# A change to a kernel

A Trainium2 kernel in raw Bass. Each change is traced through the code before it is run; then its result is given, and at the end why.

## The inputs

The reference program's inputs, by name, type and shape:

~~~text
x: float32 [4, 512, 256]
ctx_1024: float32 [4, 512, 256]
g_xattn: float32 [2]
g_ffn: float32 [2]
L0_ffn_gate_w: float32 [32, 256]
L0_ffn_expert_gate: float32 [32, 128, 256]
L0_ffn_expert_up: float32 [32, 128, 256]
L0_ffn_expert_down: float32 [32, 256, 128]
L0_ffn_shared_gate_w: float32 [128, 256]
L0_ffn_shared_up_w: float32 [128, 256]
L0_ffn_shared_down_w: float32 [256, 128]
L1_xattn_w_sim: float32 [768]
L1_xattn_b_sim: float32 [1]
L1_xattn_W_qv: float32 [1024, 256]
L1_xattn_b_qv: float32 [256]
L1_ffn_gate_w: float32 [8, 256]
L1_ffn_gate_bias: float32 [8]
L1_ffn_w1: float32 [8, 256, 256]
L1_ffn_w3: float32 [8, 256, 256]
L1_ffn_w2: float32 [8, 256, 256]
L1_ffn_sw1: float32 [512, 256]
L1_ffn_sw3: float32 [512, 256]
L1_ffn_sw2: float32 [256, 512]
~~~

## The kernel

This version passes the check below. Parts that the changes do not touch are left out, as marked.

~~~python
from contextlib import ExitStack
import concourse.bass as bass
from concourse import mybir
P = 128
BATCH, SEQ, DIM = 4, 512, 256
TOKENS = BATCH * SEQ
TILES = TOKENS // P
TPB = SEQ // P
CH = DIM // P
HEADS, HD = 16, 16
PAIRS = HEADS // 2
BAND = 64
WIN = P + 2 * BAND
# ... lines 14 to 21 left out
FF = 128
UNITS = TILES * PAIRS
WCOLS = 2 * CH * FF + DIM
E0, TOP0, GROUPS0, TOPG0 = 32, 8, 8, 4
E1, TOP1 = 8, 2
SH0, SH1 = 1, 4
SLOTS = P
# ... lines 29 to 34 stand in the diff
ACT = mybir.ActivationFunctionType
AX_X = mybir.AxisListType.X
F32 = mybir.dt.float32
# ... lines 38 to 42 left out
RMAX = bass.bass_isa.ReduceOp.max
RADD = bass.bass_isa.ReduceOp.add
def f32(ap):
    return ap.bitcast(F32)
def late(t, n):
    return not isinstance(t, int) or t >= n
def gated_xattn_moe_kernel(nc, x_in, kt_in, v_in, ctx_in, ctxt_in, consts_in, gates_in, rw0_in, w0_in,
                           wsim_in, w1row_in, bsim_in, wqv_in, bqv_in, rw1_in, rbias1_in, w1_in, out):
    ctx = ExitStack()
    with ctx:
        def sb(name, shape, dt, scope=ctx):
            return scope.enter_context(nc.sbuf_tensor(name, shape, dt))
        def sem(name):
            return ctx.enter_context(nc.semaphore(name))
        bank = [ctx.enter_context(nc.psum_tensor(f"bank{i}", [P, 512], F32)) for i in range(8)]
# ... lines 58 to 63 left out
        tg = sb("tg", [P, 4], F32)
# ... lines 65 to 70 left out
        ybuf = [nc.dram_tensor(f"slot_rows{L}", (BLOCKS[L] * SLOTS, DIM), F32).ap() for L in range(2)]
# ... lines 72 to 86 left out
        pth = sb("pth", [P, 4, 2, WIN], F16, a0)
        ptl = sb("ptl", [P, 4, 2, WIN], F16, a0)
# ... lines 89 to 92 left out
        xn = sb("xn", [P, TILES, DIM], F32)
# ... lines 94 to 97 left out
        iota_col = sb("iota_col", [P, BLOCKS[0], 8], F16)
# ... lines 99 to 101 left out
        before = sb("before", [P, P], BF16)
        ones = sb("ones", [P, P], BF16)
        slot_of = sb("slot_of", [P, TILES, 8], U32)
        ysum = band_f32[:, 0:2 * DIM].rearrange("p (a d) -> p a d", a=2)
        rt = ExitStack()
# ... lines 107 to 110 left out
        xgt = sb("xgt", [P, 3, CH * P], F32, rt)
        ssil = sb("ssil", [P, 2, P], F32, rt)
# ... lines 113 to 120 stand in the diff
        sil = sb("sil", [P, 2, 512], F32, rt)
        hid = sb("hid", [P, 2, 512], F32, rt)
# ... lines 123 to 150 left out
        lgt = sb("lgt", [E0, 2, SEQ], F32, rt)
# ... lines 152 to 160 left out
        rsum = sb("rsum", [P, TILES], F32, rt)
        rrec = sb("rrec", [P, TILES], F32, rt)
# ... lines 163 to 199 stand in the diff
        rd1 = sb("rd1", [P, TPB], F32, a1)
        msim = sb("msim", [P, TPB], F32, a1)
# ... lines 202 to 204 left out
        eb = sb("eb", [P, TPB], F32, a1)
        ebs = sb("ebs", [P, 1], F32, a1)
        ebt = sb("ebt", [P, 1], F32, a1)
        ebr = sb("ebr", [P, 1], F32, a1)
        batt = sb("batt", [P, TPB], F32, a1)
# ... lines 210 to 220 left out
        s_ln = [sem(f"ln_stats{i}") for i in range(4)]
        s_lnp = [sem(f"ln_rsqrt{i}") for i in range(4)]
# ... lines 223 to 225 left out
        s_kst0 = s_yst = [sem(f"stored{g}_") for g in range(4)]
# ... lines 227 to 282 left out
        class Moe:
            def __init__(self, n):
                self.n = {k: n * v for k, v in LEFT.items()}
                self.rs = sem(f"route_step{n}")
                self.wload = [sem(f"w_loaded_{i}_{n}") for i in range(2)]
# ... lines 288 to 317 left out
                self.bexp = own["bexp"]
                self.brow = own["brow"]
# ... lines 320 to 336 stand in the diff
        TURN_BANKS = (0, 1, 4, 5)
        S_TURN = (0, 1, 3, 5, 6, 7, 8, 9)
# ... lines 339 to 343 left out
        def bank_free(pe, t, turn):
            tt, before = (t, turn - 4) if turn >= 4 else (t - 1, turn + 6)
            if isinstance(tt, int) and (tt < 0 or (tt + 1 >= TILES and before in Q_TURN)):
                return
            if before in Q_TURN:
                pe.wait_ge(s_qst, 2 * (tt + 1) + Q_TURN.index(before) + 1)
            else:
                pe.wait_ge(s_p, 8 * tt + S_TURN.index(before) + 1)
        def q_transpose(pe, t, h, par, to):
            pe.wait_ge(s_ql, t + 1)
            for j in range(4):
                src = f32(qn[:, par, 4 * h + j].rearrange("p a b -> p (a b)"))
                mm = pe.transpose(to[:, j * P:(j + 1) * P], src, ident)
            mm.then_inc(s_tq, 1)
        def attention_tensor(pe):
# ... lines 359 to 361 left out
            def step(t, k, par, last):
                u = 8 * t + k
                if not last:
# ... lines 365 to 378 left out
                    for hh in range(2):
                        ks = kst[:, k, 128 * t:128 * t + WIN] if isinstance(t, int) else kst[:, k, bass.ds(128 * t, WIN)]
                        mm = pe.matmul(sp[:, hh * WIN:(hh + 1) * WIN], qm[:, par, hh, k, :], ks,
# ... lines 382 to 386 left out
                if late(u, 3) and not (isinstance(u, int) and u - 3 >= UNITS):
# ... lines 388 to 390 left out
                    for hh in range(2):
                        for kb in range(2):
                            mm = pe.transpose(bank[2 + (k + 1) % 2][:, hh * WIN + kb * P:hh * WIN + kb * P + P],
                                              prob[:, (k + 1) % 4, hh, kb * P:(kb + 1) * P], ident)
                    mm.then_inc(s_pt, 1)
                if late(u, 5):
                    kk = (k - 5) % PAIRS
                    tt = t if k >= 5 else t - 1
# ... lines 399 to 656 left out
        def ln_stats(dve, n, b):
            if n == 0:
                dve.wait_ge(s_x[b], 16)
            for t in range(TPB * b, TPB * b + TPB):
                op = nc.vector.bn_stats(stats[:, t, :], x[:, t, :])
            op.then_inc(s_ln[n], 1)
            dve.wait_ge(s_ln[n], 2 * b + 1)
            for t in range(TPB * b, TPB * b + TPB):
                op = nc.vector.bn_aggr(meanvar[:, t, :], stats[:, t, :])
            op.then_inc(s_ln[n], 1)
        def ln_rsqrt(pool, n, b):
            ts = slice(TPB * b, TPB * b + TPB)
            pool.wait_ge(s_ln[n], 2 * b + 2)
            nc.gpsimd.tensor_scalar(varp[:, ts], meanvar[:, ts, 1], EPS, None, ALU.add).then_inc(s_lnp[n], 1)
            pool.wait_ge(s_lnp[n], 2 * b + 1)
            nc.gpsimd.tensor_tensor(rstd[:, ts], varp[:, ts], minus_half[:, :], ALU.pow).then_inc(s_lnp[n], 1)
        def ln_norm(dve, n, b, ready):
            dve.wait_ge(s_lnp[n], 2 * b + 2)
            for t in range(TPB * b, TPB * b + TPB):
                op = nc.vector.tensor_scalar(xn[:, t, :], x[:, t, :], meanvar[:, t, 0:1], rstd[:, t:t + 1],
                                             ALU.subtract, ALU.mult)
            op.then_inc(ready, 1)
        X_BANKS = ((0, 2), (1, 3), (6, 7), (6, 7))
# ... lines 680 to 1056 left out
        def sparse_vector(dve, L, m):
            first, blocks, halves = FIRST[L], BLOCKS[L], 1 + L
# ... lines 1059 to 1087 left out
        def moe_pool(pool, L, m, nb):
# ... lines 1089 to 1113 left out
            for v in range(min(8, 4 * nb)):
# ... lines 1115 to 1117 left out
                nc.gpsimd.tensor_tensor(hidl[:, v % 2], hid[:, v % 2], f32(hidh[:, v % 2]), ALU.subtract).then_inc(m.hl, 1)
            if nb > 3:
                low(3, 1)
        def sparse_pool(pool, L, m):
            pool.wait_ge(m.rows, m.n["rows"] + 16 * (BATCH + 1))
            pool.wait_ge(m.idx, m.n["idx"] + 1)
            first = FIRST[L]
            for i in range(BLOCKS[L]):
                if i >= XG_RING:
                    pool.wait_ge(s_sye, first + i - XG_RING + 1)
                nc.gpsimd.indirect_dma_start(
                    xg[:, (first + i) % XG_RING, 0:ROW[L]], None, rows[L],
                    bass.IndirectOffsetOnAxis(gather_idx[:, i:i + 1], 0)).then_inc(s_xg[(first + i) % XG_RING], 16)
        def y_slots_stored(pool, L, m):
# ... lines 1132 to 1156 stand in the diff
        def moe_sync(sp, L, m, nb, w_in):
            def load(e):
                if e >= 2:
                    sp.wait_ge(m.wlo, m.n["wlo"] + e - 1)
# ... lines 1161 to 1165 left out
            for b in range(BATCH):
                ts = slice(TPB * b, TPB * b + TPB)
                sp.wait_ge(m.xn, m.n["xn"] + b + 1)
                sp.dma_start(by_token[:, ts, 0:DIM], xn[:, ts, :]).then_inc(m.rows, 16)
# ... lines 1170 to 1180 left out
        def sparse_sync(sp, L, m, w_in):
            sp.wait_ge(m.exp, m.n["exp"] + 1)
            halves = 1 + L
            for e in range((E0, E1)[L] - W_RING // halves):
                sp.wait_ge(s_sy, sp.value_load(freed[0:1, e:e + 1], min_val=UNITS + 1, max_val=UNITS + FIRST[L] + halves * BLOCKS[L]))
# ... lines 1186 to 1269 left out
        def route0_vector(dve, m):
            link = Chain(dve, m.rs)
            sg = sc[:, :, :].rearrange("p t (g k) -> p t g k", g=GROUPS0)
            def first():
# ... lines 1274 to 1308 left out
        def route1_vector(dve, m):
            link = Chain(dve, m.rs)
            def first():
# ... lines 1312 to 1314 left out
            def softmax():
                dve.wait_ge(m.ra, m.n["ra"] + 1)
                link(nc.vector.tensor_reduce(rsum[:, :], rep[:, :, 0:E1], AX_X, ALU.add))
                link(nc.vector.reciprocal(rrec[:, :], rsum[:, :]))
                link(nc.vector.tensor_tensor(sc[:, :, 0:E1], rep[:, :, 0:E1], over_experts(rrec[:, :], E1), ALU.mult))
                link(nc.vector.tensor_tensor(gs[:, :, :], sc[:, :, 0:E1],
                                             rbias[:, :].unsqueeze(1).broadcast_to([P, TILES, E1]), ALU.add))
            sort, mark = mark_largest(link, TOP1)
# ... lines 1323 to 1327 left out
            def weights():
                link(nc.vector.tensor_tensor(selw[:, :, 0:E1], cmp[:, :, :], sc[:, :, 0:E1], ALU.mult))
                nc.vector.tensor_scalar(cw[:, :, 0:E1], selw[:, :, 0:E1], tg[:, 3:4], None, ALU.mult).then_inc(m.cw, 1)
            def hots(tiles):
                one_hots(dve, m, 1, tiles)
            def indices():
                gather_lists(dve, m, link, 1)
            return first, (softmax, sort, marked), (ranked, weights, hots, indices)
# ... lines 1336 to 1351 stand in the diff
        def parameters_a1(sp):
# ... lines 1353 to 1542 stand in the diff
                    dve.wait_ge(A["msim"], b)
                for j in range(TPB):
                    if 4 * b + j:
                        dve.wait_ge(A["r"], 4 * b + j)
                    nc.vector.tensor_tensor_reduce(out=junk[:, :], in0=xn[:, TPB * b + j, :], in1=w1row[:, :], scale=1.0,
# ... lines 1548 to 1568 stand in the diff
                if b:
                    dve.wait_ge(A["eb"], b)
# ... lines 1571 to 1583 stand in the diff
                dve.wait_ge(A["ebt"], b + 1)
# ... lines 1585 to 1595 stand in the diff
                dve.wait_ge(A["hbc"], b + 1)
                for c in range(CH):
# ... lines 1598 to 1708 stand in the diff
            def row_sum(b):
                pool.wait_ge(A["eb"], b + 1)
# ... lines 1711 to 1759 stand in the diff
                if s >= 1:
                    sp.wait_ge(s_klo, s)
# ... lines 1762 to 1783 left out
            sp.dma_start(gates[:, :], gates_in.broadcast_to([P, 4])).then_inc(s_gates, 16)
# ... lines 1785 to 1795 left out
            for L, (nb, w_in) in enumerate(((SH0, w0_in), (SH1, w1_in))):
                m = moe[L]
                if L == 0:
                    sp.wait_ge(s_xa, 2 * TILES)
                    sp.wait_ge(s_pv, UNITS)
                    sp.dma_start(rraw[:, :, :], rw0_in).then_inc(m.rload, 16)
                else:
                    sp.wait_ge(A["o"], TILES)
# ... lines 1804 to 1810 stand in the diff
                sp.wait_ge(s_yadd, TILES + TPB * (b + 1))
                sp.dma_start(out[:, b * TPB:(b + 1) * TPB, :], x[:, b * TPB:(b + 1) * TPB, :]).then_inc(s_out, 16)
            sp.wait_ge(s_out, 16 * BATCH)
        @block.tensor
        def _(pe):
            attention_tensor(pe)
            moe_tensor(pe, 0, moe[0], SH0)
            sparse_tensor(pe, 0, moe[0])
            tensor_a1(pe)
            moe_tensor(pe, 1, moe[1], SH1)
            sparse_tensor(pe, 1, moe[1])
        @block.scalar
        def _(act):
            attention_scalar(act)
            moe_scalar(act, 0, moe[0], SH0, route0_scalar)
            sparse_scalar(act, 0, moe[0])
            for r in range(Y_RING):
                act.wait_ge(s_yst[r], 64 + 16 * len(range(r, PFIRST[0] + PAIRED[0], Y_RING)))
            scalar_a1(act)
            moe_scalar(act, 1, moe[1], SH1, route1_scalar)
            sparse_scalar(act, 1, moe[1])
        @block.vector
        def _(dve):
            attention_vector(dve)
# ... lines 1835 to 1850 stand in the diff
            moe_pool(pool, 0, moe[0], SH0)
            sparse_pool(pool, 0, moe[0])
            y_slots_stored(pool, 0, moe[0])
            pool_a1(pool)
            moe_pool(pool, 1, moe[1], SH1)
            sparse_pool(pool, 1, moe[1])
            y_slots_stored(pool, 1, moe[1])
            for t in range(TILES):
                y_gathered(pool, 1, t)
# ... lines 1860 to 1865 left out
def kernel(**inputs):
# ... lines 1867 to 1876 left out
    tokens = a["ctx_1024"].reshape(TOKENS, DIM)
# ... lines 1878 to 1904 left out
~~~

## The check

Each version is built for the chip and then run in the instruction-level simulator with its race detector on. The run must end, and the outputs must be finite and agree with the reference within bounds. A version can fail by a data race, a semaphore race, a deadlock, NaN or inf, wrong values, a read of memory that it has not written, or a refusal by the build. The simulator fills memory that was never written with NaN and refuses most reads of bytes that still belong to an earlier tile.

## Change 1, to the kernel above

~~~diff
--- before.py
+++ after.py
@@ -29,6 +29,7 @@
 BLOCKS = ((TOKENS * TOP0 - E0) // SLOTS + E0, (TOKENS * TOP1 - E1) // SLOTS + E1)
 PAIRED = (-(-BLOCKS[0] // 2), -(-BLOCKS[1] // 2))
 ROW = (DIM + E0, DIM + E1)
+Y_TILES = 4
 XG_RING, Y_RING, W_RING = 8, 3, 4
 FIRST, PFIRST = (0, BLOCKS[0]), (0, PAIRED[0])
 ALU = mybir.AluOpType
@@ -113,8 +114,8 @@
         shid = sb("shid", [P, 2, P], F32, rt)
         sht = sb("sht", [P, 2, P], F32, rt)
         ysb = sb("ysb", [P, Y_RING, 2, DIM], F32, rt)
-        yg1 = sb("yg1", [P, 2, TOP1, DIM], F32, rt)
-        sb("tail_of_xl", [P, 8192 - 3 * CH * P - 6 * P - 2 * Y_RING * DIM - 2 * TOP1 * DIM], F32, rt)
+        yg1 = sb("yg1", [P, Y_TILES, TOP1, DIM], F32, rt)
+        sb("tail_of_xl", [P, 8192 - 3 * CH * P - 6 * P - 2 * Y_RING * DIM - Y_TILES * TOP1 * DIM], F32, rt)
         wraw = sb("wraw", [P, 2, WCOLS], F32, rt)
         wh = sb("wh", [P, 2, WCOLS], F32R, rt)
         wl = sb("wl", [P, 2, WCOLS], F32R, rt)
@@ -163,37 +164,23 @@
         rmx = sb("rmx", [P, TILES], F32, rt)
         rt.close()
         a1 = ExitStack()
-        yg0 = sb("yg0", [P, 2, TOP0, DIM], F32, a1)
-        craw = sb("craw", [P, CH, SEQ], F32, a1)
-        ctxh = sb("ctxh", [P, CH, SEQ], F32R, a1)
-        ctxl = sb("ctxl", [P, CH, SEQ], F32R, a1)
-        traw = sb("traw", [P, TPB, DIM], F32, a1)
-        tokh = sb("tokh", [P, TPB, DIM], F32R, a1)
-        tokl = sb("tokl", [P, TPB, DIM], F32R, a1)
-        enc = sb("enc", [P, 3, CH, SEQ], F32, a1)
-        ench = sb("ench", [P, 3, CH, SEQ], F32R, a1)
-        encl = sb("encl", [P, 3, CH, SEQ], F32R, a1)
+        yg0 = sb("yg0", [P, Y_TILES, TOP0, DIM], F32, a1)
+        craw = sb("craw", [P, 2, CH, SEQ], F32, a1)
+        traw = sb("traw", [P, 2, TPB, DIM], F32, a1)
+        enc = sb("enc", [P, CH, SEQ], F32, a1)
         aenc = sb("aenc", [P, CH, SEQ], F32, a1)
-        aench = sb("aench", [P, CH, SEQ], F32R, a1)
-        aencl = sb("aencl", [P, CH, SEQ], F32R, a1)
-        prob1 = sb("prob1", [P, 2, TPB, SEQ], F32, a1)
-        p1th = sb("p1th", [P, TPB, SEQ], F32R, a1)
-        p1tl = sb("p1tl", [P, TPB, SEQ], F32R, a1)
-        hqh = sb("hqh", [P, CH, SEQ], F32R, a1)
-        hql = sb("hql", [P, CH, SEQ], F32R, a1)
+        prob1 = sb("prob1", [P, TPB, SEQ], F32, a1)
+        p1t = sb("p1t", [P, TPB, SEQ], F32, a1)
+        hq = sb("hq", [P, CH, SEQ], F32, a1)
         prod = sb("prod", [P, CH, SEQ], F32, a1)
-        prodh = sb("prodh", [P, CH, SEQ], F32R, a1)
-        prodl = sb("prodl", [P, CH, SEQ], F32R, a1)
         wqv = sb("wqv", [P, 4 * CH, DIM], F32, a1)
-        wqh = sb("wqh", [P, 3 * CH, DIM], F32R, a1)
-        wql = sb("wql", [P, 3 * CH, DIM], F32R, a1)
         w14 = sb("w14", [P, CH, DIM], F32, a1)
         wsim = sb("wsim", [P, 2, CH], F32, a1)
         w1row = sb("w1row", [P, DIM], F32, a1)
-        bqv = sb("bqv", [P, DIM], F32, a1)
-        bqvg = sb("bqvg", [P, DIM], F32, a1)
+        bqv1 = sb("bqv1", [1, DIM], F32, a1)
+        ones1 = sb("ones1", [1, P], F32, a1)
         bsim = sb("bsim", [P, 1], F32, a1)
-        junk = bqv
+        junk = sb("junk", [P, DIM], F32, a1)
         rterm = sb("rterm", [P, TPB], F32, a1)
         nm1 = sb("nm1", [P, TPB], F32, a1)
         den1 = sb("den1", [P, TPB], F32, a1)
@@ -320,17 +307,18 @@
                 self.exp = own["exp"]
                 self.rows = own["rows"]
         moe = [Moe(0), Moe(1)]
-        s_a1 = {n: sem("a1_" + n) for n in (
-            "par", "bq", "wq", "wqs", "ctx_t", "ctx", "chi", "clo", "thi", "tlo", "xn", "tr", "enc", "elo",
-            "a", "ahi", "alo", "r", "sim", "nm", "p", "rd", "pn", "pt", "pth", "ptl", "msim", "mx", "gmx", "ngmx", "eb", "ebt",
-            "ebr", "batt", "hb", "hbc", "w14", "whi", "wlo", "hq", "hqh", "hql", "prod", "prh", "prl", "xb", "o", "x")}
+        A = {n: sem("a1_" + n) for n in (
+            "par", "wq", "ctx_t0", "ctx_t1", "ctx0", "ctx1", "xn", "tr", "enc", "a", "r", "sim", "nm", "p", "rd", "pn", "pt", "pth",
+            "msim", "mx", "gmx", "ngmx", "eb", "ebt", "ebr", "batt", "hb", "hbc", "w14", "hq", "hqh", "prod", "o", "x",
+            "one")}
         s_out = sem("out_stored")
         s_tabs = sem("tables_filled")
         s_xtl = sem("slots_copied")
         s_sye = sem("s_y_scaled")
         s_sw = sem("expert_loaded")
         s_xg = [sem(f"gathered_{i}_") for i in range(XG_RING)]
-        s_yg = [sem(f"y_gathered_{i}_") for i in range(2)]
+        s_yg = [sem(f"y_gathered_{i}_") for i in range(Y_TILES)]
+        s_ytree = sem("y_tree")
         s_ysum = sem("y_summed")
         s_yadd = sem("y_sum_added")
         block = ctx.enter_context(nc.Block())
@@ -1132,25 +1120,37 @@
             for r in range(Y_RING):
                 pool.wait_ge(s_yst[r], 64 + 16 * len(range(r, PFIRST[L] + PAIRED[L], Y_RING)))
             pool.wait_ge(m.acc, m.n["acc"] + 4 * (SH0, SH1)[L])
-        def y_gathered(pool, L, t):
+        def y_gathered(pool, L, t, first=0, last=TOP0):
+            yg = (yg0, yg1)[L]
+            if t >= Y_TILES and first == 0:
+                pool.wait_ge(s_ysum, TILES * L + t - Y_TILES + 1)
+            for j in range(first, min(last, (TOP0, TOP1)[L])):
+                nc.gpsimd.indirect_dma_start(
+                    yg[:, t % Y_TILES, j, :], None, ybuf[L],
+                    bass.IndirectOffsetOnAxis(slot_of[:, t, j:j + 1], 0)).then_inc(s_yg[t % Y_TILES], 16)
+        def y_pair_added(dve, L, t):
             top, yg = (TOP0, TOP1)[L], (yg0, yg1)[L]
-            if t >= 2:
-                pool.wait_ge(s_ysum, TILES * L + t - 1)
-            for j in range(top):
-                nc.gpsimd.indirect_dma_start(
-                    yg[:, t % 2, j, :], None, ybuf[L],
-                    bass.IndirectOffsetOnAxis(slot_of[:, t, j:j + 1], 0)).then_inc(s_yg[t % 2], 16)
-        def y_added(dve, L, t):
-            top, yg = (TOP0, TOP1)[L], (yg0, yg1)[L]
-            dve.wait_ge(s_yg[t % 2], 16 * (TOP0 * TILES // 2 * L + top * (t // 2 + 1)))
-            if L == 0:
-                nc.vector.tensor_reduce(ysum[:, t % 2, :], yg[:, t % 2, :, :].rearrange("p j d -> p d j"), AX_X,
-                                        ALU.add).then_inc(s_ysum, 1)
-            else:
-                nc.vector.tensor_tensor(ysum[:, t % 2, :], yg[:, t % 2, 0, :], yg[:, t % 2, 1, :],
-                                        ALU.add).then_inc(s_ysum, 1)
-            dve.wait_ge(s_ysum, TILES * L + t + 1)
-            nc.vector.tensor_tensor(x[:, t, :], x[:, t, :], ysum[:, t % 2, :], ALU.add).then_inc(s_yadd, 1)
+            n = top
+            while n > 2:
+                n //= 2
+                for tt in (t, t + 1):
+                    q = tt % Y_TILES
+                    if 2 * n == top:
+                        dve.wait_ge(s_yg[q], 16 * (TOP0 * TILES // Y_TILES * L + top * (tt // Y_TILES + 1)))
+                    else:
+                        dve.wait_ge(s_ytree, 2 * t + tt - t + 1)
+                    nc.vector.tensor_tensor(yg[:, q, 0:n, :], yg[:, q, 0:n, :], yg[:, q, n:2 * n, :],
+                                            ALU.add).then_inc(s_ytree, 1)
+            for tt in (t, t + 1):
+                q = tt % Y_TILES
+                if L == 0:
+                    dve.wait_ge(s_ytree, 2 * t + 2 + tt - t + 1)
+                else:
+                    dve.wait_ge(s_yg[q], 16 * (TOP0 * TILES // Y_TILES + top * (tt // Y_TILES + 1)))
+                nc.vector.tensor_tensor(ysum[:, tt % 2, :], yg[:, q, 0, :], yg[:, q, 1, :], ALU.add).then_inc(s_ysum, 1)
+            for tt in (t, t + 1):
+                dve.wait_ge(s_ysum, TILES * L + tt + 1)
+                nc.vector.tensor_tensor(x[:, tt, :], x[:, tt, :], ysum[:, tt % 2, :], ALU.add).then_inc(s_yadd, 1)
         def stats_of_summed(dve, b):
             dve.wait_ge(s_yadd, TPB * (b + 1))
             ln_stats(dve, 2, b)
@@ -1336,16 +1336,15 @@
         def route1_scalar(act, m):
             act.wait_ge(m.rs, 2)
             nc.scalar.activation(rep[:, :, 0:E1], msc[:, :, 0:E1], ACT.Exp).then_inc(m.ra, 1)
-        A = s_a1
         def sync_a1(sp):
-            sp.wait_ge(s_sy, UNITS + BLOCKS[0])
+            sp.wait_ge(s_sye, BLOCKS[0])
             for b in range(BATCH):
-                if b:
-                    sp.wait_ge(A["clo"], b)
-                sp.dma_start(craw[:, :, :], ctxt_in[:, :, b * SEQ:(b + 1) * SEQ]).then_inc(A["ctx_t"], 16)
-                if b:
-                    sp.wait_ge(A["tlo"], b)
-                sp.dma_start(traw[:, :, :], ctx_in[:, b * TPB:(b + 1) * TPB, :]).then_inc(A["ctx"], 16)
+                if b >= 2:
+                    sp.wait_ge(A["sim"], 4 * (b - 1))
+                sp.dma_start(craw[:, b % 2], ctxt_in[:, :, b * SEQ:(b + 1) * SEQ]).then_inc(A[f"ctx_t{b % 2}"], 16)
+                if b >= 2:
+                    sp.wait_ge(A["hq"], 2 * (b - 1))
+                sp.dma_start(traw[:, b % 2], ctx_in[:, b * TPB:(b + 1) * TPB, :]).then_inc(A[f"ctx{b % 2}"], 16)
                 if b == 0:
                     sp.dma_start(rraw[:, :, 0:E1], rw1_in).then_inc(moe[1].rload, 16)
                     sp.dma_start(rbias[:, :], rbias1_in.broadcast_to([P, E1])).then_inc(moe[1].rload, 16)
@@ -1353,190 +1352,115 @@
             sp.dma_start(wsim[:, :, :], wsim_in).then_inc(A["par"], 16)
             sp.dma_start(w1row[:, :], w1row_in.broadcast_to([P, DIM])).then_inc(A["par"], 16)
             sp.dma_start(bsim[:, :], bsim_in.broadcast_to([P, 1])).then_inc(A["par"], 16)
-            sp.dma_start(bqv[:, :], bqv_in.broadcast_to([P, DIM])).then_inc(A["par"], 16)
+            sp.dma_start(bqv1[:, :], bqv_in).then_inc(A["par"], 16)
             sp.dma_start(wqv[:, :, :], wqv_in).then_inc(A["wq"], 16)
         def tensor_a1(pe):
             def transposes(b):
                 pe.wait_ge(A["xn"], b + 1)
-                if b >= 1:
-                    pe.wait_ge(A["a"], 2 * b)
-                if b >= 2:
-                    pe.wait_ge(A["hbc"], b - 1)
                 for c in range(CH):
                     for j in range(TPB):
                         mm = pe.transpose(bank[2 + c][:, j * P:(j + 1) * P], xn[:, TPB * b + j, c * P:(c + 1) * P],
                                           ident)
                     mm.then_inc(A["tr"], 1)
-            def scores(b, tiles):
-                pe.wait_ge(A["alo"], b + 1)
-                pe.wait_ge(A["clo"], b + 1)
-                for j in tiles:
+            def scores(b):
+                pe.wait_ge(A[f"ctx_t{b % 2}"], 16 * (b // 2 + 1))
+                pe.wait_ge(A["a"], 2 * b + 2)
+                for j in range(TPB):
                     if 4 * b + j >= 2:
                         pe.wait_ge(A["p"], 4 * b + j - 1)
-                    k = 0
                     for c in range(CH):
-                        for ap_, cp in ((aench, ctxh), (aench, ctxl), (aencl, ctxh)):
-                            mm = pe.matmul(bank[j % 2][:, :], ap_[:, c, j * P:(j + 1) * P], cp[:, c, :],
-                                           start=(k == 0), stop=(k == 5))
-                            k += 1
+                        mm = pe.matmul(bank[j % 2][:, :], aenc[:, c, j * P:(j + 1) * P], craw[:, b % 2, c, :],
+                                       start=(c == 0), stop=(c == CH - 1))
                     mm.then_inc(A["sim"], 1)
-            def probs_transposed(b, chunks):
+            def probs_transposed(b):
                 pe.wait_ge(A["pn"], 4 * b + 4)
-                for jc in chunks:
+                if b:
+                    pe.wait_ge(A["x"], 4 * b)
+                for jc in range(TPB):
                     if jc >= 2:
-                        pe.wait_ge(A["ptl"], 4 * b + jc - 1)
-                    elif b:
-                        pe.wait_ge(A["x"], 4 * b)
+                        pe.wait_ge(A["pth"], 4 * b + jc - 1)
                     for j in range(TPB):
-                        mm = pe.transpose(bank[4 + jc % 2][:, j * P:(j + 1) * P], prob1[:, b % 2, j, jc * P:(jc + 1) * P],
+                        mm = pe.transpose(bank[4 + jc % 2][:, j * P:(j + 1) * P], prob1[:, j, jc * P:(jc + 1) * P],
                                           ident)
                     mm.then_inc(A["pt"], 1)
+            def attended(b):
+                pe.wait_ge(A[f"ctx{b % 2}"], 16 * (b // 2 + 1))
+                for c in range(CH):
+                    for jc in range(TPB):
+                        if c == 0:
+                            pe.wait_ge(A["pth"], 4 * b + jc + 1)
+                        mm = pe.matmul(bank[6 + c][:, :], traw[:, b % 2, jc, c * P:(c + 1) * P], p1t[:, jc, :],
+                                       start=(jc == 0), stop=(jc == TPB - 1))
+                    mm.then_inc(A["hq"], 1)
             def context_bar(b):
                 pe.wait_ge(A["batt"], b + 1)
-                if b + 1 < BATCH:
-                    pe.wait_ge(A["a"], 2 * b + 4)
+                pe.wait_ge(A["enc"], 2 * b + 2)
                 for c in range(CH):
                     for j in range(TPB):
                         mm = pe.matmul(bank[2][:, c:c + 1], xn[:, TPB * b + j, c * P:(c + 1) * P], batt[:, j:j + 1],
                                        start=(j == 0), stop=(j == TPB - 1))
                 mm.then_inc(A["hb"], 1)
-            def attended(b):
-                pe.wait_ge(A["tlo"], b + 1)
-                if b:
-                    pe.wait_ge(A["prod"], 2 * b)
-                for c in range(CH):
-                    k = 0
-                    for jc in range(TPB):
-                        if c == 0:
-                            pe.wait_ge(A["ptl"], 4 * b + jc + 1)
-                        for tp, pp in ((tokh, p1th), (tokh, p1tl), (tokl, p1th)):
-                            mm = pe.matmul(bank[6 + c][:, :], tp[:, jc, c * P:(c + 1) * P], pp[:, jc, :],
-                                           start=(k == 0), stop=(k == 11))
-                            k += 1
-                    mm.then_inc(A["hq"], 1)
             def output(b):
-                pe.wait_ge(A["elo"], b + 1)
-                pe.wait_ge(A["wlo"], b + 1)
                 for j0 in (0, 2):
-                    for g, (fh, fl) in enumerate(((ench[:, b % 3], encl[:, b % 3]), (hqh, hql), (prodh, prodl))):
-                        if g and j0 == 0:
-                            pe.wait_ge(A["hql" if g == 1 else "prl"], 2 * b + 2)
+                    for g, f in ((1, hq), (2, prod), (0, enc)):
+                        if j0 == 0:
+                            if g == 0:
+                                pe.wait_ge(A["w14"], b + 1)
+                            else:
+                                pe.wait_ge(A["hqh" if g == 1 else "prod"], 2 * b + 2)
                         for j in (j0, j0 + 1):
-                            k = 0
+                            o = bank[4 + j % 2][:, (j // 2) * DIM:(j // 2 + 1) * DIM]
+                            if g == 1:
+                                pe.matmul(o, ones1[:, :], bqv1[:, :], start=True, stop=False)
                             for c in range(CH):
-                                for fp, wp in ((fh, wqh), (fh, wql), (fl, wqh)):
-                                    mm = pe.matmul(bank[4 + j % 2][:, (j // 2) * DIM:(j // 2 + 1) * DIM], fp[:, c, j * P:(j + 1) * P],
-                                                   wp[:, CH * g + c, :], start=(g == 0 and k == 0),
-                                                   stop=(g == 2 and k == 5))
-                                    k += 1
-                            if g == 2:
+                                w = w14[:, c, :] if g == 0 else wqv[:, CH * g + c, :]
+                                mm = pe.matmul(o, f[:, c, j * P:(j + 1) * P], w, start=False, stop=(g == 0 and c == CH - 1))
+                            if g == 0:
                                 mm.then_inc(A["o"], 1)
-            transposes(0)
-            scores(0, range(TPB))
-            transposes(1)
+            pe.wait_ge(A["par"], 64)
+            pe.wait_ge(A["wq"], 16)
+            pe.wait_ge(A["one"], 1)
             for b in range(BATCH):
-                probs_transposed(b, (0, 1))
-                if b + 1 < BATCH:
-                    scores(b + 1, (0, 1))
+                transposes(b)
+                scores(b)
+                probs_transposed(b)
+                attended(b)
                 context_bar(b)
-                probs_transposed(b, (2, 3))
-                if b + 1 < BATCH:
-                    scores(b + 1, (2, 3))
-                attended(b)
                 if b == BATCH - 1:
                     x_transposes(pe, moe[1], 0)
                     x_transposes(pe, moe[1], 1)
                 output(b)
-                if b + 2 < BATCH:
-                    transposes(b + 2)
         def scalar_a1(act):
             def encoder(b):
-                if b >= 3:
-                    act.wait_ge(A["o"], 4 * (b - 2))
-                    act.wait_ge(A["prod"], 2 * (b - 2))
                 for c in range(CH):
                     act.wait_ge(A["tr"], 2 * b + c + 1)
-                    nc.scalar.activation(ench[:, b % 3, c, :], bank[2 + c][:, :], ACT.Copy)
-                    nc.scalar.activation(enc[:, b % 3, c, :], bank[2 + c][:, :], ACT.Copy).then_inc(A["enc"], 1)
-            def scaled_high(b):
-                if b:
-                    act.wait_ge(A["sim"], 4 * b)
-                for c in range(CH):
-                    act.wait_ge(A["a"], 2 * b + c + 1)
-                    nc.scalar.activation(aench[:, c, :], aenc[:, c, :], ACT.Copy).then_inc(A["ahi"], 1)
-            def context(b):
-                act.wait_ge(A["ctx_t"], 16 * b + 16)
-                if b:
-                    act.wait_ge(A["sim"], 4 * b)
-                nc.scalar.activation(ctxh[:, :, :], craw[:, :, :], ACT.Copy).then_inc(A["chi"], 1)
-            def tokens(b):
-                act.wait_ge(A["ctx"], 16 * b + 16)
-                if b:
-                    act.wait_ge(A["hq"], 2 * b)
-                nc.scalar.activation(tokh[:, :, :], traw[:, :, :], ACT.Copy).then_inc(A["thi"], 1)
-            def softmax(b, tiles):
-                if b >= 2 and 0 in tiles:
-                    act.wait_ge(A["pt"], 4 * (b - 1))
-                for j in tiles:
+                    nc.scalar.activation(enc[:, c, :], bank[2 + c][:, :], ACT.Copy).then_inc(A["enc"], 1)
+            def softmax(b):
+                for j in range(TPB):
                     act.wait_ge(A["nm"], 4 * b + j + 1)
-                    nc.scalar.activation(prob1[:, b % 2, j, :], bank[j % 2][:, :], ACT.Exp, bias=nm1[:, j:j + 1],
+                    nc.scalar.activation(prob1[:, j, :], bank[j % 2][:, :], ACT.Exp, bias=nm1[:, j:j + 1],
                                          accum_out=den1[:, j:j + 1]).then_inc(A["p"], 1)
             def row_exp(b):
                 act.wait_ge(A["ngmx"], b + 1)
                 nc.scalar.activation(eb[:, :], msim[:, :], ACT.Exp, bias=ngmx1[:, :],
                                      accum_out=ebs[:, :]).then_inc(A["eb"], 1)
-            def probs_high(b, chunks):
-                if b and 0 in chunks:
-                    act.wait_ge(A["hq"], 2 * b)
-                for jc in chunks:
+            def probs_copied(b):
+                for jc in range(TPB):
                     act.wait_ge(A["pt"], 4 * b + jc + 1)
-                    nc.scalar.activation(p1th[:, jc, :], bank[4 + jc % 2][:, :], ACT.Copy).then_inc(A["pth"], 1)
-            def weights_high(b):
-                act.wait_ge(A["w14"], b + 1)
-                if b:
-                    act.wait_ge(A["o"], 4 * b)
-                nc.scalar.activation(wqh[:, 0:CH, :], w14[:, :, :], ACT.Copy).then_inc(A["whi"], 1)
-            def attended_high(b):
+                    nc.scalar.activation(p1t[:, jc, :], bank[4 + jc % 2][:, :], ACT.Copy).then_inc(A["pth"], 1)
+            def attended_copied(b):
                 for c in range(CH):
                     act.wait_ge(A["hq"], 2 * b + c + 1)
-                    nc.scalar.activation(hqh[:, c, :], bank[6 + c][:, :], ACT.Copy).then_inc(A["hqh"], 1)
-            def product_high(b):
-                for c in range(CH):
-                    act.wait_ge(A["prod"], 2 * b + c + 1)
-                    nc.scalar.activation(prodh[:, c, :], prod[:, c, :], ACT.Copy).then_inc(A["prh"], 1)
-            context(0)
-            encoder(0)
-            scaled_high(0)
-            tokens(0)
-            act.wait_ge(A["wq"], 16)
-            nc.scalar.activation(wqh[:, CH:3 * CH, :], wqv[:, CH:3 * CH, :], ACT.Copy).then_inc(A["wqs"], 1)
-            softmax(0, range(TPB))
-            row_exp(0)
-            context(1)
-            encoder(1)
-            scaled_high(1)
+                    nc.scalar.activation(hq[:, c, :], bank[6 + c][:, :], ACT.Copy).then_inc(A["hqh"], 1)
             for b in range(BATCH):
-                probs_high(b, (0, 1))
-                if b + 1 < BATCH:
-                    softmax(b + 1, (0, 1))
-                weights_high(b)
-                probs_high(b, (2, 3))
-                if b + 1 < BATCH:
-                    softmax(b + 1, (2, 3))
-                if b + 2 < BATCH:
-                    context(b + 2)
-                attended_high(b)
-                if b + 1 < BATCH:
-                    row_exp(b + 1)
-                product_high(b)
+                encoder(b)
+                softmax(b)
+                probs_copied(b)
+                row_exp(b)
+                attended_copied(b)
                 if b == BATCH - 1:
                     x_high(act, moe[1], 0)
                     x_high(act, moe[1], 1)
-                if b + 2 < BATCH:
-                    encoder(b + 2)
-                    scaled_high(b + 2)
-                if b + 1 < BATCH:
-                    tokens(b + 1)
         def vector_a1(dve):
             def row_terms(b):
                 if b:
@@ -1548,21 +1472,20 @@
                                                    scalar=bsim[:, 0:1], op0=ALU.mult, op1=ALU.add,
                                                    accum_out=rterm[:, j:j + 1]).then_inc(A["r"], 1)
             def encoder(b):
-                if b:
-                    dve.wait_ge(A["alo"], b)
                 for c in range(CH):
                     dve.wait_ge(A["enc"], 2 * b + c + 1)
                     nc.vector.tensor_scalar(aenc[:, c, :], bank[2 + c][:, :], wsim[:, 1, c:c + 1], wsim[:, 0, c:c + 1],
                                             ALU.mult, ALU.add).then_inc(A["a"], 1)
-            def scaled_low(b):
-                dve.wait_ge(A["ahi"], 2 * b + 2)
-                nc.vector.tensor_tensor(aencl[:, :, :], aenc[:, :, :], f32(aench[:, :, :]),
-                                        ALU.subtract).then_inc(A["alo"], 1)
-            def maxima(b, tiles):
-                for j in tiles:
-                    dve.wait_ge(A["sim"], 4 * b + j + 1)
-                    nc.vector.tensor_reduce(nm1[:, j:j + 1], bank[j % 2][:, :], AX_X, ALU.max,
-                                            negate=True).then_inc(A["nm"], 1)
+            def maximum(b, j):
+                dve.wait_ge(A["sim"], 4 * b + j + 1)
+                nc.vector.tensor_reduce(nm1[:, j:j + 1], bank[j % 2][:, :], AX_X, ALU.max,
+                                        negate=True).then_inc(A["nm"], 1)
+            def normalised(b, j):
+                dve.wait_ge(A["p"], 4 * b + j + 1)
+                nc.vector.reciprocal(rd1[:, j:j + 1], den1[:, j:j + 1]).then_inc(A["rd"], 1)
+                dve.wait_ge(A["rd"], 4 * b + j + 1)
+                nc.vector.tensor_scalar(prob1[:, j, :], prob1[:, j, :], rd1[:, j:j + 1], None,
+                                        ALU.mult).then_inc(A["pn"], 1)
             def row_maxima(b):
                 dve.wait_ge(A["nm"], 4 * b + 4)
                 dve.wait_ge(A["r"], 4 * b + 4)
@@ -1571,13 +1494,7 @@
                 nc.vector.tensor_tensor(msim[:, :], rterm[:, :], nm1[:, :], ALU.subtract).then_inc(A["msim"], 1)
                 dve.wait_ge(A["msim"], b + 1)
                 nc.vector.tensor_reduce(mx1[:, :], msim[:, :], AX_X, ALU.max).then_inc(A["mx"], 1)
-            def normalised(b):
-                for j in range(TPB):
-                    dve.wait_ge(A["p"], 4 * b + j + 1)
-                    nc.vector.reciprocal(rd1[:, j:j + 1], den1[:, j:j + 1]).then_inc(A["rd"], 1)
-                    dve.wait_ge(A["rd"], 4 * b + j + 1)
-                    nc.vector.tensor_scalar(prob1[:, b % 2, j, :], prob1[:, b % 2, j, :], rd1[:, j:j + 1], None,
-                                            ALU.mult).then_inc(A["pn"], 1)
+            def negated_maximum(b):
                 dve.wait_ge(A["gmx"], b + 1)
                 nc.vector.tensor_scalar(ngmx1[:, :], gmx1[:, :], -1.0, None, ALU.mult).then_inc(A["ngmx"], 1)
             def row_softmax(b):
@@ -1585,11 +1502,11 @@
                 nc.vector.reciprocal(ebr[:, :], ebt[:, :]).then_inc(A["ebr"], 1)
                 dve.wait_ge(A["ebr"], b + 1)
                 nc.vector.tensor_scalar(batt[:, :], eb[:, :], ebr[:, 0:1], None, ALU.mult).then_inc(A["batt"], 1)
-            def probs_low(b, chunks):
-                for jc in chunks:
-                    dve.wait_ge(A["pth"], 4 * b + jc + 1)
-                    nc.vector.tensor_tensor(p1tl[:, jc, :], bank[4 + jc % 2][:, :], f32(p1th[:, jc, :]),
-                                            ALU.subtract).then_inc(A["ptl"], 1)
+            def products(b):
+                for c in range(CH):
+                    dve.wait_ge(A["hqh"], 2 * b + c + 1)
+                    nc.vector.tensor_tensor(prod[:, c, :], enc[:, c, :], bank[6 + c][:, :],
+                                            ALU.mult).then_inc(A["prod"], 1)
             def weights_by_bar(b):
                 dve.wait_ge(A["hb"], b + 1)
                 nc.vector.tensor_copy(hbar[:, :], bank[2][:, 0:CH]).then_inc(A["hbc"], 1)
@@ -1598,111 +1515,54 @@
                     op = nc.vector.scalar_tensor_tensor(out=w14[:, c, :], in0=wqv[:, 3 * CH + c, :], scalar=hbar[:, c:c + 1],
                                                         in1=wqv[:, c, :], op0=ALU.mult, op1=ALU.add)
                 op.then_inc(A["w14"], 1)
-            def weights_low(b):
-                dve.wait_ge(A["whi"], b + 1)
-                nc.vector.tensor_tensor(wql[:, 0:CH, :], w14[:, :, :], f32(wqh[:, 0:CH, :]),
-                                        ALU.subtract).then_inc(A["wlo"], 1)
-            def features(b):
-                for c in range(CH):
-                    dve.wait_ge(A["hqh"], 2 * b + c + 1)
-                    nc.vector.tensor_tensor(prod[:, c, :], enc[:, b % 3, c, :], bank[6 + c][:, :],
-                                            ALU.mult).then_inc(A["prod"], 1)
-                    nc.vector.tensor_tensor(hql[:, c, :], bank[6 + c][:, :], f32(hqh[:, c, :]),
-                                            ALU.subtract).then_inc(A["hql"], 1)
-                for c in range(CH):
-                    dve.wait_ge(A["prh"], 2 * b + c + 1)
-                    nc.vector.tensor_tensor(prodl[:, c, :], prod[:, c, :], f32(prodh[:, c, :]),
-                                            ALU.subtract).then_inc(A["prl"], 1)
             def residual(b):
-                dve.wait_ge(A["xb"], TPB * (b + 1))
                 for j in (0, 2, 1, 3):
                     t = TPB * b + j
                     if j < 2:
                         dve.wait_ge(A["o"], t + 3)
                     nc.vector.scalar_tensor_tensor(out=x[:, t, :], in0=bank[4 + j % 2][:, (j // 2) * DIM:(j // 2 + 1) * DIM], scalar=tg[:, 1:2],
                                                    in1=x[:, t, :], op0=ALU.mult, op1=ALU.add).then_inc(A["x"], 1)
+            y_pair_added(dve, 0, 0)
+            y_pair_added(dve, 0, 2)
+            stats_of_summed(dve, 0)
+            nc.vector.memset(ones1[:, :], 1.0).then_inc(A["one"], 1)
             dve.wait_ge(A["par"], 64)
-            nc.vector.tensor_scalar(bqvg[:, :], bqv[:, :], tg[:, 1:2], None, ALU.mult).then_inc(A["bq"], 1)
-            encoder(0)
-            scaled_low(0)
-            dve.wait_ge(A["xn"], 1)
-            row_terms(0)
-            y_added(dve, 0, 4)
-            maxima(0, range(TPB))
-            row_maxima(0)
-            y_added(dve, 0, 5)
-            normalised(0)
-            row_softmax(0)
-            y_added(dve, 0, 6)
-            y_added(dve, 0, 7)
-            stats_of_summed(dve, 1)
-            dve.wait_ge(A["wqs"], 1)
-            nc.vector.tensor_tensor(wql[:, CH:3 * CH, :], wqv[:, CH:3 * CH, :], f32(wqh[:, CH:3 * CH, :]),
-                                    ALU.subtract)
-            ln_norm(dve, 2, 1, A["xn"])
-            encoder(1)
-            scaled_low(1)
-            dve.wait_ge(A["xn"], 2)
-            row_terms(1)
-            y_added(dve, 0, 8)
+            ln_norm(dve, 2, 0, A["xn"])
             for b in range(BATCH):
-                probs_low(b, (0, 1))
+                encoder(b)
+                if b:
+                    residual(b - 1)
+                dve.wait_ge(A["xn"], b + 1)
+                row_terms(b)
+                maximum(b, 0)
+                maximum(b, 1)
+                normalised(b, 0)
+                maximum(b, 2)
+                normalised(b, 1)
+                maximum(b, 3)
+                row_maxima(b)
+                normalised(b, 2)
+                normalised(b, 3)
+                if b:
+                    dve.wait_ge(A["x"], 4 * b)
+                    ln_stats(dve, 3, b - 1)
+                negated_maximum(b)
                 if b + 1 < BATCH:
-                    maxima(b + 1, (0, 1))
+                    y_pair_added(dve, 0, 4 * b + 4)
+                products(b)
+                row_softmax(b)
                 weights_by_bar(b)
-                probs_low(b, (2, 3))
-                if b < 2:
-                    y_added(dve, 0, 4 * b + 9)
-                weights_low(b)
-                if b == BATCH - 1:
-                    ln_stats(dve, 3, 2)
+                if b:
+                    ln_norm(dve, 3, b - 1, moe[1].xn)
                 if b + 1 < BATCH:
-                    maxima(b + 1, (2, 3))
-                    row_maxima(b + 1)
-                    normalised(b + 1)
-                if b < 2:
-                    y_added(dve, 0, 4 * b + 10)
-                    y_added(dve, 0, 4 * b + 11)
-                    stats_of_summed(dve, b + 2)
-                features(b)
-                if b + 1 < BATCH:
-                    row_softmax(b + 1)
-                if b < 2:
-                    ln_norm(dve, 2, b + 2, A["xn"])
-                if b < 1:
-                    y_added(dve, 0, 12)
-                if b + 2 < BATCH:
-                    encoder(b + 2)
-                    scaled_low(b + 2)
-                if b == BATCH - 1:
-                    dve.wait_ge(A["elo"], BATCH)
+                    y_pair_added(dve, 0, 4 * b + 6)
+                    stats_of_summed(dve, b + 1)
+                    ln_norm(dve, 2, b + 1, A["xn"])
+                else:
                     x_low(dve, moe[1], 0)
-                    ln_norm(dve, 3, 2, moe[1].xn)
                     x_low(dve, moe[1], 1)
-                if b == BATCH - 2:
-                    ln_stats(dve, 3, 0)
-                    ln_stats(dve, 3, 1)
-                    ln_norm(dve, 3, 0, moe[1].xn)
-                    ln_norm(dve, 3, 1, moe[1].xn)
-                residual(b)
-                if b + 2 < BATCH:
-                    dve.wait_ge(A["xn"], b + 3)
-                    row_terms(b + 2)
+            residual(BATCH - 1)
         def pool_a1(pool):
-            def context_low(b):
-                pool.wait_ge(A["chi"], b + 1)
-                nc.gpsimd.tensor_tensor(ctxl[:, :, :], craw[:, :, :], f32(ctxh[:, :, :]), ALU.subtract).then_inc(A["clo"], 1)
-            def encoder_low(b):
-                pool.wait_ge(A["enc"], 2 * b + 2)
-                nc.gpsimd.tensor_tensor(encl[:, b % 3], enc[:, b % 3], f32(ench[:, b % 3]),
-                                        ALU.subtract).then_inc(A["elo"], 1)
-            def token_low(b):
-                pool.wait_ge(A["thi"], b + 1)
-                nc.gpsimd.tensor_tensor(tokl[:, :, :], traw[:, :, :], f32(tokh[:, :, :]), ALU.subtract).then_inc(A["tlo"], 1)
-            def add_bias(b):
-                pool.wait_ge(A["xn"], b + 1)
-                for t in range(TPB * b, TPB * b + TPB):
-                    nc.gpsimd.tensor_tensor(x[:, t, :], x[:, t, :], bqvg[:, :], ALU.add).then_inc(A["xb"], 1)
             def row_max(b):
                 pool.wait_ge(A["mx"], b + 1)
                 nc.gpsimd.partition_all_reduce(gmx1[:, :], mx1[:, :], P, RMAX).then_inc(A["gmx"], 1)
@@ -1711,49 +1571,24 @@
                 nc.gpsimd.partition_all_reduce(ebt[:, :], ebs[:, :], P, RADD).then_inc(A["ebt"], 1)
             for t in range(TPB):
                 y_gathered(pool, 0, t)
-            ln_rsqrt(pool, 2, 0)
-            context_low(0)
-            encoder_low(0)
-            y_gathered(pool, 0, 4)
-            row_max(0)
-            y_gathered(pool, 0, 5)
-            row_sum(0)
-            pool.wait_ge(A["bq"], 1)
-            add_bias(0)
-            token_low(0)
-            y_gathered(pool, 0, 6)
-            y_gathered(pool, 0, 7)
-            ln_rsqrt(pool, 2, 1)
-            context_low(1)
-            y_gathered(pool, 0, 8)
-            encoder_low(1)
-            add_bias(1)
+            y_gathered(pool, 0, TPB, 0, 6)
             for b in range(BATCH):
-                if b < 2:
-                    y_gathered(pool, 0, 4 * b + 9)
+                t = TPB * (b + 1)
+                ln_rsqrt(pool, 2, b)
                 if b + 1 < BATCH:
-                    row_max(b + 1)
-                if b < 2:
-                    y_gathered(pool, 0, 4 * b + 10)
+                    y_gathered(pool, 0, t, 6, 8)
+                    y_gathered(pool, 0, t + 1)
+                row_max(b)
                 if b + 1 < BATCH:
-                    row_sum(b + 1)
-                if b < 2:
-                    y_gathered(pool, 0, 4 * b + 11)
-                    ln_rsqrt(pool, 2, b + 2)
+                    y_gathered(pool, 0, t + 2, 0, 6)
+                if b:
+                    ln_rsqrt(pool, 3, b - 1)
+                row_sum(b)
+                if b + 1 < BATCH:
+                    y_gathered(pool, 0, t + 2, 6, 8)
+                    y_gathered(pool, 0, t + 3)
                 if b + 2 < BATCH:
-                    context_low(b + 2)
-                if b == 0:
-                    y_gathered(pool, 0, 12)
-                if b + 2 < BATCH:
-                    add_bias(b + 2)
-                if b + 1 < BATCH:
-                    token_low(b + 1)
-                if b + 2 < BATCH:
-                    encoder_low(b + 2)
-                else:
-                    ln_rsqrt(pool, 3, 2 * b - BATCH)
-                    if b < BATCH - 1:
-                        ln_rsqrt(pool, 3, 2 * b - BATCH + 1)
+                    y_gathered(pool, 0, t + 4, 0, 6)
         @block.sync
         def _(sp):
             def load_keys(s):
@@ -1804,7 +1639,7 @@
                 moe_sync(sp, L, m, nb, w_in)
                 sparse_sync(sp, L, m, w_in)
                 if L == 0:
-                    sp.wait_ge(s_sy, UNITS + BLOCKS[0])
+                    sp.wait_ge(s_sye, BLOCKS[0])
                     parameters_a1(sp)
                     sync_a1(sp)
             for b in range(BATCH):
@@ -1835,16 +1670,12 @@
             moe_vector(dve, 0, moe[0], SH0, *route0_vector(dve, moe[0]))
             sparse_vector(dve, 0, moe[0])
             dve.wait_ge(moe[0].rows, moe[0].n["rows"] + 16 * (BATCH + 1))
-            for t in range(TPB):
-                y_added(dve, 0, t)
-            stats_of_summed(dve, 0)
-            ln_norm(dve, 2, 0, A["xn"])
             vector_a1(dve)
             dve.wait_ge(A["x"], TILES)
             moe_vector(dve, 1, moe[1], SH1, *route1_vector(dve, moe[1]))
             sparse_vector(dve, 1, moe[1])
-            for t in range(TILES):
-                y_added(dve, 1, t)
+            for t in range(0, TILES, 2):
+                y_pair_added(dve, 1, t)
         @block.gpsimd
         def _(pool):
             attention_pool(pool)
~~~

### Trace

1. The hunks in order.
 - `Y_TILES = 4`.
 - `yg1` grows from 2 to 4 slots; the filler `tail_of_xl` shrinks by as much.
 - The `a1` buffers: `yg0` gets 4 slots, `craw`/`traw` 2 each. All high/low pairs go, `enc` and `prob1` become single, `bqv1`/`ones1` are new, and `junk` gets its own bytes.
 - Semaphores: `A` is trimmed, "one", "ctx_t0/1" and "ctx0/1" are new; `s_yg` becomes 4, `s_ytree` is new.
 - `y_gathered` takes a range; `y_added` becomes `y_pair_added`.
 - `sync_a1` waits on `s_sye` and double-buffers.
 - `tensor_a1` becomes a serial loop of plain fp32 matmuls over banks 0 to 7.
 - `scalar_a1`, `vector_a1` and `pool_a1` are reordered to match.
 - The two sync waits and the vector block's calls change.

2. Space. `yg1` takes 4*2*256 = 2048 floats and the filler is 8192-768-768-1536-2048 = 3072, so that region is still 8192 floats. The new `a1` list is shorter than the old one: six [P,3,CH,SEQ]-class or weight split buffers go. Growth is not in question.

3. `s_ytree` for L = 0. Each pair does 8→4 (two increments) and 4→2 (two), so pair t starts at 2t. Pair 0: the second level waits 1 and 2, and the final sum waits `2 * t + 2 + tt - t + 1` = 3 and 4. Pair 6 starts at 12 and waits 13, 14, 15, 16. Pair 14 waits 29 to 32. For L = 1, top is 2, the while body is skipped and the `s_yg` wait stands in its place. The counts agree.

4. `s_yg`. A slot takes TILES/4 = 4 tiles of 8 gathers, so 32 increments of 16 in layer 0, which is `TOP0 * TILES // Y_TILES`. Tile 4 (slot 0) waits 16*16 = 256. Could tile 4's gather count toward tile 0's wait? The first part waits `s_ysum` >= 1, which follows tile 0's sum; the part 6 to 8 follows it on the queue. Layer 1's first tile in slot 0 waits 16*(32+2) = 544. Closed.

5. Could the pool and vector queues block each other? In pool trip 0, gather 4 needs `s_ysum` 1 and gather 5 needs 2, both from the pairs before the loop. `row_max(0)` needs "mx", which the vector queue raises before `negated_maximum`. Gathers 6 and 7 need 3 and 4, already met. Gather 8 needs 5, given by pair 4, which precedes `products(0)`. `ln_rsqrt(2, 1)` follows gather 8, and the vector queue has issued `stats_of_summed(dve, 1)` by then. In trip 1, `ln_rsqrt(3, 0)` follows `row_max(1)`, and `ln_stats(dve, 3, 0)` stands before `negated_maximum(1)`. Trip 3 gathers nothing. No cycle.

6. Output bias. `pe.matmul(o, ones1[:, :], bqv1[:, :], start=True, stop=False)` has K = 1, M = 128, N = 256. Both operands start at partition 0, and "par" 64 and "one" 1 are waited. In bank 4, tile j = 0 finishes all three factors before j = 2 issues its own start, so the cleared bits harm no open sum. `residual` reads bank 4 only after "o" >= 4b+3, when j = 2 has ended. The old `bqv*tg` followed by an add equals the new sum scaled by `tg`. Closed.

7. Reuse of single buffers.
 - `encoder(b+1)` on scalar waits "tr", raised by transposes issued after `output(b)`, so `enc` is no longer read by the tensor queue; matmuls complete in program order.
 - `hq` and `p1t` follow the same chain through "hq" and "pt".
 - `w14` of trip b+1 waits "hb", after `output(b)`.
 - `prob1` is refilled after "nm" of b+1, past `probs_transposed(b)`.
 - `craw` slot b%2 is reloaded after "sim" >= 4(b-1): for b = 2 that is 4, the last score of trip 0. `traw` waits "hq" 2 in the same way. Closed.

8. Banks 6 and 7. `attended(b+1)` overwrites them; `output(b)` waited "hqh" and "prod" >= 2b+2, so both readers are done. Banks 4 and 5: `probs_transposed` waits "x" >= 4b. Banks 0 and 1: a score tile waits "p" of the tile two earlier.

9. Among bank 2's users within the loop are the encoder transposes, the `context_bar` columns and the `hbar` copy. Before `context_bar(b)` the tensor queue has waited "a" 2b+2 and "enc" 2b+2. Does `transposes(b+1)` wait for `nc.vector.tensor_copy(hbar[:, :], bank[2][:, 0:CH])`? The explicit "hbc" wait is removed, but `output(b)` waits "w14" >= b+1, and the vector queue raises that only after waiting "hbc" >= b+1. Closed for b = 0, 1, 2 into the next trip.

10. Bank 2 in the last trip. After `context_bar(3)` the queue runs `x_transposes(pe, moe[1], 0)` before `output(3)`, so the "w14" wait of step 9 comes too late for it. `X_BANKS = ((0, 2), (1, 3), (6, 7), (6, 7))` gives batch 0 banks 0 and 2. What orders this write to bank 2 after the copy of `hbar`, which itself waits "hb" >= 4?

11. Candidates for that order. The last waits before it on the tensor queue are "batt" >= 4 and "enc" >= 8, both ahead of the `context_bar` matmuls and so ahead of the copy. The body of `x_transposes` is left out; its input is batch 0's normalised `xn`, published on `moe[1].xn` by `ln_norm(dve, 3, 0, moe[1].xn)` in vector trip 1. By the count that `moe_sync` shows for batch b, `m.n["xn"] + b + 1`, batch 0 needs one increment, long since given. No printed line makes it wait for "hbc" 4 or "w14" 4.

12. The old order closed this differently. `context_bar(b)` came before `probs_transposed(b, (2, 3))` and `attended(b)`; the latter waited "ptl" up to 4b+4, and on the vector queue `weights_by_bar(b)` stood before `probs_low(b, (2, 3))` and waited "hbc". With "ptl" and that position gone, the order is lost.

13. Consequence. The transposes write bank 2 across all 128 partitions, columns of `hbar` included, while the vector copy may still be reading it. The Trainium skill's PSUM page says TensorE writing and VectorE reading one bank and quadrant together is a collision and must be guarded with a semaphore. Four transposes into bank 0 may delay the write in time, but delay is no order.

14. Remaining places. Bank 0 in that call is free through "pn" 16, bank 1 likewise, and bank 3 through "a" 8. `s_sye` reaches `BLOCKS[0]` by the one-per-block count in `sparse_pool`. Where the sparse rings lie relative to `craw` depends on omitted allocations, so nothing is claimed there.

15. Weighing. Pair sums, gathers, bias and buffer reuse all close. One fault stands: the last trip's batch 0 transposes into bank 2 are unordered with the `hbar` copy. It is missing on every schedule, so a race detector should report it before any value is compared; wrong values would be the second form. Only an unseen wait inside `x_transposes` could rescue it. The forecast is a data race on PSUM.

Verdict before the run: it fails with a data race (chance of passing: 9 in 100).

### Result

The version failed with a data race.

~~~text
PsumBankConflict: PSUM bank conflict (core 0): DVE READ(bank2) and the earlier PE WRITE(bank2) both use PSUM bank 2, partitions 0-31, and nothing orders them: the earlier instruction is PE instruction #3623 and engine DVE is only synchronized with PE instructions through #3615.
Prior Instruction I-10140 :  PE Matmult out=[dt.float32@bank2_set+384:[[512, 128], [1, 128]]] in=[dt.float32@consts_set:[[1154, 128], [1, 128]], dt.float32@xn_set+896:[[4096, 128], [1, 128]]] start_tensor_calc=True stop_tensor_calc=True is_transpose=True tile_size=(128, 128) tile_position=(0, 0)  update:S[moe_tr]++1
Current Instruction I-23787 : DVE TensorCopy wait:S[a1_hb]>=4 out=[dt.float32@hbar_set:[[2, 128], [1, 2]]] in=[dt.float32@bank2_set:[[512, 128], [1, 2]]]  update:S[a1_hbc]++1
~~~

## Trying a fix

Steps 10 and 13 found this fault. The copy waiting `S[a1_hb]>=4` is `hbar`'s; through it DVE knows PE only to #3615, while transpose #3623 (`moe_tr`) has already written bank2. A repair makes the tensor queue wait for "hbc" 4 before `x_transposes(pe, moe[1], 0)`.

~~~diff
--- before.py
+++ after.py
@@ -1428,4 +1428,5 @@
                 context_bar(b)
                 if b == BATCH - 1:
+                    pe.wait_ge(A["hbc"], BATCH)
                     x_transposes(pe, moe[1], 0)
                     x_transposes(pe, moe[1], 1)
~~~

Each trip raises "hbc" once, at completion of the copy, so count 4 orders the last copy before either transpose group. No deadlock follows: the copy needs "hb" 4, given by `context_bar(3)` ahead of the new wait, and `products(3)` and `row_softmax(3)` need nothing from the transposes. Banks 0, 1 and 3 are already free, and earlier trips are held by "w14". The remaining risk is a later fault, in layer 1 or in left-out allocations, that this one hid. Chance of passing: 89 in 100.

The patched version failed with a data race.

~~~text
RaceCondition: Single-core race (core 0)
WRITE(consts) without proper synchronization with prior op READ(consts) which is DVE instruction #1823, but this WRITE is only synchronized with DVE instructions through #1822.
Prior Instruction I-24761 : DVE TensorTensor wait:S[y_summed]>=17 out=[dt.float32@x_set:[[4096, 128], [1, 256]]] in=[dt.float32@x_set:[[4096, 128], [1, 256]], dt.float32@consts_set+130:[[1154, 128], [1, 256]]] op=AluOpType.add  update:S[y_sum_added]++1
Current Instruction I-24765 : DVE TensorTensor wait:S[y_gathered_2_]>=544 out=[dt.float32@consts_set+130:[[1154, 128], [1, 256]]] in=[dt.float32@yg1_set+1024:[[2048, 128], [1, 256]], dt.float32@yg1_set+1280:[[2048, 128], [1, 256]]] op=AluOpType.add  update:S[y_summed]++1
~~~

### A second try, on top of the first

The bank fault is gone. The first try's cause was right, and its wait holds; another fault that it hid now shows, in layer 1's sums. I-24761 waits `S[y_summed]>=17`, so it is tile 0's add into `x`, reading `ysum` slot 0 (consts_set+130). I-24765 waits `S[y_gathered_2_]>=544`, so it is tile 2's sum, writing that slot. Tile 0's sum, tile 1's sum (#1822), tile 0's add (#1823) and tile 1's add come in that order, and "y_summed" 17 and 18 reach only #1822. The removed `y_added` summed tile 1 after tile 0's add and waited for it; `y_pair_added` sums both tiles before either add. In layer 0 the `s_ytree` waits cover the earlier adds; layer 1 skips the tree. Each layer 1 sum must therefore wait for the add two tiles earlier, `s_yadd` at `TILES + tt - 1`.

~~~diff
--- before.py
+++ after.py
@@ -1147,4 +1147,5 @@
                     dve.wait_ge(s_ytree, 2 * t + 2 + tt - t + 1)
                 else:
+                    dve.wait_ge(s_yadd, TILES + tt - 1)
                     dve.wait_ge(s_yg[q], 16 * (TOP0 * TILES // Y_TILES + top * (tt // Y_TILES + 1)))
                 nc.vector.tensor_tensor(ysum[:, tt % 2, :], yg[:, q, 0, :], yg[:, q, 1, :], ALU.add).then_inc(s_ysum, 1)
~~~

Layer 0 leaves `s_yadd` at 16. Tile 2 then waits 17, which is tile 0's add; tile 3 waits 18, tile 1's; tile 15 waits 30, tile 13's. Tiles 0 and 1 wait 15 and 16, long reached. Every counted add stands earlier on the vector queue, so no deadlock arises. Gather slots stay guarded by `s_ysum`. The fault sat in the closing sums, so little is left to hide beyond the final stores and the comparison of values. Chance of passing: 93 in 100.

The patched version passed the check.

The run confirms both waits together; the patched version was not run on a chip. The first wait removes the bank fault, and the second gives layer 1's sums the order that the checker asks for. Nothing shown says that a chip would overwrite `ysum` too early without the second wait: tile 1's add stands between tile 0's add and tile 2's sum on one in-order queue. The first wait also holds back the transposes into bank 0, which needed no order with the copy of `hbar`; those into bank 2 needed it. For layer 1's tiles 0 and 1 the `s_yadd` counts name layer 0 adds, which the vector queue has already waited for in `stats_of_summed(dve, 3)` (`s_yadd` >= 16), so there the new wait is surplus. The rest of the change is kept.

## Why change 1 failed

Two engines that use one PSUM bank and quadrant need an order between them; the checker applies this rule and the Trainium skill's PSUM page states it. Before the change `attended(b)` stood between `context_bar(b)` and `x_transposes` and waited "ptl", which the vector queue raised for chunks 2 and 3 after `weights_by_bar(b)`. Now `output(3)` waits "w14", hence "hbc", only after the transposes. A chip is exposed as well: an overlap raises `PSUM_COLLISION`, and transposes that land first replace the `hbar` columns.

The second rule is the checker's, in the second message: a VectorE write to a buffer must be ordered after its last reader by a wait, its own or an earlier one on its queue, or by an explicit drain, even on the same engine. `y_added` had that through its own `s_ysum` wait, since tile t's sum stood after the add of tile t-1. A pair puts both sums before both adds, so in layer 1 that wait stops short of the add that last read the slot, by one instruction for tile 2.

The trace in hindsight. The forecast of the first run was right, by the right cause: step 10 found the pair and step 12 the protection that was lost.

Step 2: "six [P,3,CH,SEQ]-class or weight split buffers go" is false; four go: `ench`, `encl`, `wqh`, `wql`. Step 5: "has issued `stats_of_summed(dve, 1)` by then" is false; gather 8 needs `s_ysum` 5, and the stats follow pair 6, so `ln_rsqrt` simply waits. No cycle results.

The doubt in step 11 about an unseen wait inside `x_transposes` is settled by the first message: none orders the pair. Step 14 on `s_sye` rested on left-out lines.

Step 15's "Pair sums, gathers, bias and buffer reuse all close" and "One fault stands" are false. Steps 3 and 4 counted `s_ytree` and `s_yg`, but no step asked what orders a sum's write to `ysum` after the add that read that slot two tiles earlier. The run of the first try shows that the check fails on this in layer 1. The patched version passed with both waits.

To carry over. When a schedule is reordered, made serial or paired, check for each reuse of a PSUM bank or a buffer slot, the last trip's special calls and the layer that skips a branch included, that the writer is ordered after the last reader, since a removed block or the old order may have carried that wait.
